# A change to a kernel

A Trainium2 kernel in raw Bass. Each change is traced through the code before it is run; then its result is given, and at the end why.

## The reference

~~~python
import numpy as np
import jax
import jax.numpy as jnp
def _softmax(x, axis=-1):
    return jax.nn.softmax(x, axis=axis)
def _gelu(x):
    return jax.nn.gelu(x, approximate=True)
def _silu(x):
    return jax.nn.silu(x)
def _sigmoid(x):
    return jax.nn.sigmoid(x)
def _layernorm(x, axis=-1, eps=1e-05):
    m = jnp.mean(x, axis=axis, keepdims=True)
    v = jnp.var(x, axis=axis, keepdims=True)
    return (x - m) / jnp.sqrt(v + eps)
def _scatter_add(tgt, idx, src, axis=0):
    return tgt.at[idx].add(src)
def _segment_sum(src, seg, n):
    return jax.ops.segment_sum(src, seg, n)
kernel_name = 'mk_macaron_d1_jaxref_r4_7a5e9a'
def setup_inputs(seed: int=0):
    np.random.seed(seed)
    _w = jnp.asarray
    def _L0_attn_setup():
        import jax, jax.numpy as jnp
        import numpy as np
        DIM = 256
        NUM_HEADS = 16
        DIM_HEAD = DIM // NUM_HEADS
        def _softmax(logits, axis=-1):
            logits = logits - jnp.max(logits, axis=axis, keepdims=True)
            e = jnp.exp(logits)
            return e / jnp.sum(e, axis=axis, keepdims=True)
        key = jax.random.key(seed)
        kx, kq, kk, kv, ko = jax.random.split(key, 5)
        s = 1.0 / np.sqrt(DIM)
        return {'x': jax.random.normal(kx, (4, 512, DIM), dtype=jnp.float32), 'Wq': jax.random.uniform(kq, (DIM, DIM), jnp.float32, -s, s), 'Wk': jax.random.uniform(kk, (DIM, DIM), jnp.float32, -s, s), 'Wv': jax.random.uniform(kv, (DIM, DIM), jnp.float32, -s, s), 'Wo': jax.random.uniform(ko, (DIM, DIM), jnp.float32, -s, s)}
    _L0_attn_in = _L0_attn_setup()
    def _L0_ffn_setup():
        import jax, jax.numpy as jnp
        import numpy as np
        BLOCK = 16
        _GRID = jnp.array([0.0, 0.5, 1.0, 1.5, 2.0, 3.0, 4.0, 6.0], dtype=jnp.float32)
        _MID = jnp.array([0.25, 0.75, 1.25, 1.75, 2.5, 3.5, 5.0], dtype=jnp.float32)
        def fp4_quant_dequant(x):
            shape = x.shape
            xb = x.reshape(shape[:-1] + (shape[-1] // BLOCK, BLOCK))
            scale = jnp.max(jnp.abs(xb), axis=-1, keepdims=True) / 6.0
            scale = jnp.maximum(scale, jnp.float32(1e-12))
            xn = xb / scale
            idx = jnp.searchsorted(_MID, jnp.abs(xn))
            q = _GRID[idx] * jnp.sign(xn) * scale
            return q.reshape(shape)
        def fp4_linear(x, w):
            xq = fp4_quant_dequant(x)
            wq = fp4_quant_dequant(w)
            return jnp.einsum('bsk,nk->bsn', xq, wq)
        key = jax.random.key(seed)
        k1, k2, k3, k4 = jax.random.split(key, 4)
        H, I = (256, 704)
        x = jax.random.normal(k1, (4, 1024, H), dtype=jnp.float32)
        w_gate = jax.random.normal(k2, (I, H), dtype=jnp.float32) * 0.02
        w_up = jax.random.normal(k3, (I, H), dtype=jnp.float32) * 0.02
        w_down = jax.random.normal(k4, (H, I), dtype=jnp.float32) * 0.02
        return {'x': x, 'w_gate': w_gate, 'w_up': w_up, 'w_down': w_down}
    _L0_ffn_in = _L0_ffn_setup()
    _d = {'L0_attn_x': _L0_attn_in['x'], 'L0_attn_Wq': _L0_attn_in['Wq'], 'L0_attn_Wk': _L0_attn_in['Wk'], 'L0_attn_Wv': _L0_attn_in['Wv'], 'L0_attn_Wo': _L0_attn_in['Wo'], 'L0_ffn_w_gate': _L0_ffn_in['w_gate'], 'L0_ffn_w_up': _L0_ffn_in['w_up'], 'L0_ffn_w_down': _L0_ffn_in['w_down']}
    _x0 = _d['L0_attn_x']
    _d['L0_attn_x'] = jax.random.normal(jax.random.fold_in(jax.random.key(seed), 1), (8, 1024, 256), dtype=_x0.dtype)
    del _x0
    return _d
def reference(L0_attn_x, L0_attn_Wq, L0_attn_Wk, L0_attn_Wv, L0_attn_Wo, L0_ffn_w_gate, L0_ffn_w_up, L0_ffn_w_down):
    def _L0_attn_ref(x, Wq, Wk, Wv, Wo):
        import jax, jax.numpy as jnp
        import numpy as np
        DIM = 256
        NUM_HEADS = 16
        DIM_HEAD = DIM // NUM_HEADS
        def _softmax(logits, axis=-1):
            logits = logits - jnp.max(logits, axis=axis, keepdims=True)
            e = jnp.exp(logits)
            return e / jnp.sum(e, axis=axis, keepdims=True)
        B, T, D = x.shape
        H, Dh = (NUM_HEADS, DIM_HEAD)
        q = (x @ Wq.T).reshape(B, T, H, Dh).transpose(0, 2, 1, 3)
        k = (x @ Wk.T).reshape(B, T, H, Dh).transpose(0, 2, 1, 3)
        v = (x @ Wv.T).reshape(B, T, H, Dh).transpose(0, 2, 1, 3)
        scale = Dh ** (-0.5)
        logits = jnp.einsum('bhqd,bhkd->bhqk', q, k) * scale
        causal_mask = jnp.triu(jnp.ones((T, T), dtype=bool), k=1)
        neg = -jnp.finfo(logits.dtype).max
        logits = jnp.where(causal_mask, neg, logits)
        attn = _softmax(logits, axis=-1)
        out = jnp.einsum('bhqk,bhkd->bhqd', attn, v)
        out = out.transpose(0, 2, 1, 3).reshape(B, T, D)
        return out @ Wo.T
    def _L0_ffn_ref(x, w_gate, w_up, w_down):
        import jax, jax.numpy as jnp
        import numpy as np
        BLOCK = 16
        _GRID = jnp.array([0.0, 0.5, 1.0, 1.5, 2.0, 3.0, 4.0, 6.0], dtype=jnp.float32)
        _MID = jnp.array([0.25, 0.75, 1.25, 1.75, 2.5, 3.5, 5.0], dtype=jnp.float32)
        def fp4_quant_dequant(x):
            shape = x.shape
            xb = x.reshape(shape[:-1] + (shape[-1] // BLOCK, BLOCK))
            scale = jnp.max(jnp.abs(xb), axis=-1, keepdims=True) / 6.0
            scale = jnp.maximum(scale, jnp.float32(1e-12))
            xn = xb / scale
            idx = jnp.searchsorted(_MID, jnp.abs(xn))
            q = _GRID[idx] * jnp.sign(xn) * scale
            return q.reshape(shape)
        def fp4_linear(x, w):
            xq = fp4_quant_dequant(x)
            wq = fp4_quant_dequant(w)
            return jnp.einsum('bsk,nk->bsn', xq, wq)
        gate = fp4_linear(x, w_gate)
        y = fp4_linear(x, w_up)
        h = jax.nn.silu(gate) * y
        return fp4_linear(h, w_down)
    x = L0_attn_x
    x = x + 0.5 * _L0_ffn_ref(_layernorm(x, axis=-1), L0_ffn_w_gate, L0_ffn_w_up, L0_ffn_w_down)
    x = x + _L0_attn_ref(_layernorm(x, axis=-1), L0_attn_Wq, L0_attn_Wk, L0_attn_Wv, L0_attn_Wo)
    x = x + 0.5 * _L0_ffn_ref(_layernorm(x, axis=-1), L0_ffn_w_gate, L0_ffn_w_up, L0_ffn_w_down)
    return x
_drawn_inputs = setup_inputs
def setup_inputs(seed=0):
    import zlib
    import numpy as np
    out = dict(_drawn_inputs(seed))
    spreads = {}
    factors = {'L0_attn_Wq': 5.036, 'L0_attn_Wk': 4.892}
    for name, (base, spread) in spreads.items():
        noise = np.random.default_rng([zlib.crc32(name.encode()), seed]).standard_normal(out[name].shape)
        drawn = base * np.exp(spread * noise) if base else spread * noise
        out[name] = jnp.asarray(drawn.astype(out[name].dtype))
    for name, factor in factors.items():
        out[name] = (out[name] * factor).astype(out[name].dtype)
    return out
~~~

## The kernel

This version passes the check below. Parts that the changes do not touch are left out, as marked.

~~~python
import numpy as np
import concourse.bass as bass
from concourse import mybir
from contextlib import ExitStack
F32 = mybir.dt.float32
BF16 = mybir.dt.bfloat16
F32R = mybir.dt.float32r
U32 = mybir.dt.uint32
ALU = mybir.AluOpType
ACT = mybir.ActivationFunctionType
AX = mybir.AxisListType
P = 128
BATCH, SEQ, DIM = 8, 1024, 256
HIDDEN = 704
HEADS, DH = 16, 16
ROWS = BATCH * SEQ
TILES = ROWS // P
# ... lines 18 to 24 left out
CHUNK = 512
# ... lines 26 to 28 left out
MAGIC_SCALE = float(2 ** 22)
# ... lines 30 to 33 left out
GROUPS = HEADS // GROUP
STACK = 6 * DH
STACK_MAX = STACK + 2
VCOLS = DH + 1
VPAD = 32
RING = 4
MASKED = -1.0e30
# ... lines 41 to 44 left out
def spread(ap, n=BLK):
    return ap.unsqueeze(2).broadcast_to([ap.shape[0], ap.shape[1], n])
def passes(a, b):
    return (a[0], b[0]), (a[0], b[1]), (a[1], b[0])
def build(nc, x_in, wq_in, wk_in, wv_in, wo_in, wg_in, wu_in, wd_in, y_out):
    V, S, G, T = nc.vector, nc.scalar, nc.gpsimd, nc.tensor
    top = ExitStack()
    with top:
        def sem(name):
            return top.enter_context(nc.semaphore(name))
        def sb(ctx, name, shape, dt):
            return ctx.enter_context(nc.sbuf_tensor(name, shape, dt))
        gu_ps = top.enter_context(nc.psum_tensor("gu_ps", [P, 3, CHUNK], F32))
        xd_ps = top.enter_context(nc.psum_tensor("xd_ps", [P, CHUNK], F32))
        hT_ps = top.enter_context(nc.psum_tensor("hT_ps", [P, 2, CHUNK], F32))
        av_ps = top.enter_context(nc.psum_tensor("av_ps", [P, 2, CHUNK], F32))
        bank = [gu_ps[:, 0, :], gu_ps[:, 1, :], gu_ps[:, 2, :], xd_ps[:, :]]
        wide = [hT_ps[:, :, :], av_ps[:, :, :]]
        xs = sb(top, "xs", [P, TILES, DIM], F32)
        def split_weight(ctx, name, shape):
            return [sb(ctx, f"{name}_{part}", shape, F32R) for part in ("hi", "lo")]
        wguT = split_weight(top, "wguT", [P, KD, 2 * HIDDEN])
        wdT = split_weight(top, "wdT", [P, KH - 1, DIM])
        assert 2 * LAST_H == P
        wdT_last, wdT_last_hi = (sb(top, n, [P, DIM], F32R) for n in ("wdT_last", "wdT_last_hi"))
        woT = split_weight(top, "woT", [P, KD, DIM])
        ident = sb(top, "ident", [P, P], F32)
        neg_ident = sb(top, "neg_ident", [P, P], F32R)
        ident_bf = sb(top, "ident_bf", [P, P], BF16)
        mask_qk = sb(top, "mask_qk", [P, CHUNK], F32)
        mask_kq = sb(top, "mask_kq", [P, P], BF16)
        minus_half = sb(top, "minus_half", [P, 4], F32)
        eps_tile = sb(top, "eps_tile", [P, 4], F32)
        def group_buffers(ctx, r):
            return (sb(ctx, f"q_stack{r}", [P, GROUP, SEQ], BF16), sb(ctx, f"k_stack{r}", [P, GROUP, SEQ], BF16),
                    sb(ctx, f"v_group{r}", [P, SEQ_TILES, GROUP, VCOLS], F32))
        ring = [group_buffers(top, 0)]
        attn_in = [ring[0][r // 2][:, :, :].bitcast(F32).rearrange("p h t -> p (h t)")[:, r % 2 * KD * CHUNK:(r % 2 + 1) * KD * CHUNK]
                   .rearrange("p (k c) -> p k c", k=KD) for r in range(4)]
        part_max = sb(top, "part_max", [P, GROUP, SEQ_TILES, 2], F32)
        until_qkv = top.enter_context(ExitStack())
# ... lines 86 to 91 left out
        o_rows, inverse_all = (nc.dram_tensor(n, [BATCH * GROUPS, 2 * GROUP, DH, CHUNK], F32, kind="Internal").ap()
# ... lines 93 to 97 left out
        def keep_busy(pe, to, weight, n):
            cols = to.shape[-1]
            for _ in range(n):
                last = T.matmul(to, weight[:, 0:P], weight[:, 0:cols], start=True, stop=True)
# ... lines 102 to 106 left out
        zeroed, consts, negated, w_scaled, w_rec, w_over, w_mag, w_u, w_fp4, w_tp, w_hi, w_rest, w_lo = (
            sem(n) for n in ("w_zeroed", "consts", "negated", "w_scaled", "w_rec", "w_over", "w_mag", "w_u", "w_fp4", "w_tp",
# ... lines 109 to 112 left out
        def weight_prep(ctx):
# ... lines 114 to 165 left out
            def sync(sp):
                sp.wait_ge(zeroed, 1)
                for w, (src, rows) in enumerate(((wg_in, gate_rows), (wu_in, up_rows))):
# ... lines 169 to 176 left out
                for w, src in enumerate((wq_in, wk_in, wv_in, wo_in)):
# ... lines 178 to 186 left out
            def gpsimd(pool, part):
                def over_scale(w, cs):
                    for c in cs:
                        _, v, r, of = piece(w, c)
                        pool.wait_ge(w_rec, w + 1)
                        G.tensor_tensor(blocks(v), blocks(r), spread(rec[:, w, of]), ALU.mult).then_inc(w_over, 1)
                def times_scale(w):
                    for c in range(W_CHUNKS):
                        n, v, r, of = piece(w, c)
                        pool.wait_ge(w_fp4, n + 1)
                        G.tensor_tensor(blocks(r), blocks(v), spread(neg_scale[:, w, of]), ALU.mult).then_inc(w_ready[w], 1)
                if part == 0:
                    G.memset(ident[:], 0.0).then_inc(consts, 1)
                    G.memset(mask_qk[:], 0.0).then_inc(consts, 1)
                    G.memset(mask_kq[:], 0.0).then_inc(consts, 1)
                    G.memset(minus_half[:], -0.5).then_inc(consts, 1)
                    G.memset(eps_tile[:], EPS).then_inc(consts, 1)
                    pool.wait_ge(consts, 5)
                    G.affine_select(out=ident[:], in_=ident[:], compare_op=ALU.not_equal, fill=1.0, base=0,
                                    pattern=[[-1, P]], channel_multiplier=1).then_inc(consts, 1)
                    G.affine_select(out=mask_qk[:], in_=mask_qk[:], compare_op=ALU.is_ge, fill=MASKED, base=CHUNK - P,
                                    pattern=[[-1, CHUNK]], channel_multiplier=1).then_inc(consts, 1)
                    G.affine_select(out=mask_kq[:], in_=mask_kq[:], compare_op=ALU.is_ge, fill=MASKED, base=0,
                                    pattern=[[1, P]], channel_multiplier=-1).then_inc(consts, 1)
                    pool.wait_ge(consts, 6)
                    G.tensor_copy(ident_bf[:], ident[:]).then_inc(consts, 1)
                    over_scale(0, (0, 1, 2))
                if part == 1:
                    over_scale(1, (0,))
                if part == 2:
                    over_scale(1, (1, 2))
                if part == 3:
# ... lines 219 to 221 left out
            def vector(dve, part):
                def scale(w):
# ... lines 224 to 233 left out
                def fp4(w, cs):
                    for c in cs:
                        n, v, _, _ = piece(w, c)
# ... lines 237 to 241 left out
                        V.scalar_tensor_tensor(out=v, in0=av, scalar=MAGIC_FLOOR, in1=u, op0=ALU.max,
                                               op1=ALU.subtract).then_inc(w_fp4, 1)
                if part == 0:
                    V.memset(wdT_last_hi[LAST_H:P, :].bitcast(F32), 0.0)
                    V.memset(gate_rows[:, KH - 1, :], 0.0)
                    V.memset(up_rows[:, KH - 1, :], 0.0).then_inc(zeroed, 1)
                    dve.wait_ge(consts, 6)
                    V.tensor_scalar(neg_ident[:], ident[:], -1.0, None, ALU.mult).then_inc(negated, 1)
                    scale(0)
                    scale(1)
                if part == 1:
                    fp4(0, (0, 1))
                if part == 2:
# ... lines 255 to 261 left out
                if part == 4:
                    scale(2)
                    dve.wait_ge(w_rec, 3)
                    dve.wait_ge(w_ready[0], W_CHUNKS)
                    for c in range(W_CHUNKS):
                        _, v, r, of = piece(2, c)
# ... lines 268 to 270 left out
            def tensor(pe, part):
                def transposes(q):
                    after, turns, _ = groups[q]
                    if after is None:
# ... lines 275 to 281 left out
                    for slot, (src, at, rows) in enumerate(turns):
                        last = T.matmul(ps_of(q)[:, at:at + rows], src, ident[0:rows, 0:rows], is_transpose=True,
                                        start=slot == 0, stop=True, skip_group_check=True)
                    last.then_inc(w_tp, 1)
                def less_high(q):
                    pe.wait_ge(w_hi, q + 1)
                    for rows, at, a, b, high, _, _ in groups[q][2]:
                        last = T.matmul(ps_part(q, rows, at, a, b), neg_ident[:], high, start=False, stop=True,
                                        skip_group_check=True)
                    last.then_inc(w_rest, 1)
                def three(qs):
                    transposes(qs[0])
                    transposes(qs[1])
                    less_high(qs[0])
                    transposes(qs[2])
                    less_high(qs[1])
                    less_high(qs[2])
                if part == 0:
                    pe.wait_ge(consts, 9)
                    pe.wait_ge(negated, 1)
                    three(QKV)
                if part == 5:
                    three(GATE)
                    three(UP)
                    transposes(OUT)
                if part == 6:
# ... lines 308 to 321 left out
            def scalar(act, part):
                def magnitude(w, cs):
                    for c in cs:
                        n, v, _, _ = piece(w, c)
# ... lines 326 to 328 left out
                        S.activation(hT_ps[:, n % 2, :].bitcast(F32R), v, ACT.Abs, scale=MAGIC_SCALE).then_inc(w_mag, 1)
                def high(q):
                    act.wait_ge(w_tp, q + 1)
                    for rows, at, a, b, to, _, _ in groups[q][2]:
                        last = S.copy(to, ps_part(q, rows, at, a, b))
                    last.then_inc(w_hi, 1)
                def low(q):
                    act.wait_ge(w_rest, q + 1)
                    for _, at, a, b, _, to, rows in groups[q][2]:
                        last = S.copy(to, ps_part(q, rows, at, a, b))
                    last.then_inc(w_lo, 1)
                def three(qs):
                    high(qs[0])
                    high(qs[1])
                    low(qs[0])
                    high(qs[2])
                    low(qs[1])
                    low(qs[2])
                if part == 0:
                    act.wait_ge(consts, 5)
                    S.activation(first_table[:, :], minus_half[:, :], ACT.Silu)
                    magnitude(0, (0, 1))
                if part == 1:
                    magnitude(0, (2,))
                if part == 2:
                    magnitude(1, (0, 1, 2))
                if part == 3:
                    three(QKV)
                if part == "first magnitudes":
# ... lines 358 to 364 left out
                if part == "gate 0":
# ... lines 366 to 371 left out
                    S.copy(wdT_last_hi[0:LAST_H, :], wdT_last[0:LAST_H, :].bitcast(F32)).then_inc(w_lo, 1)
# ... lines 373 to 376 left out
        OUT_FIRST = 6
# ... lines 378 to 386 left out
        def output_projection(ctx, last_group):
# ... lines 388 to 394 left out
            def chunks(part):
                if part == 0:
                    return range(OUT_FIRST)
                first = OUT_FIRST + 2 * (part - 1)
# ... lines 399 to 435 left out
            def scalar(act, part):
                def high(c):
                    if c < OUT_CHUNKS:
                        act.wait_ge(a_loaded[c % A_RING], 16 * (c // A_RING + 1))
                        out_done(act, "proj", c - A_RING)
                        S.copy(aT[0][:, c % A_RING, :, :], attn_in[c % A_RING]).then_inc(s["aT_hi"], 1)
# ... lines 442 to 473 left out
        def feed_forward(phase, store, begin=None, end=None, parts=0):
            base = phase * TILES
            s = ffn_sem
            BOTH = ("dscale", "nscale", "rec")
            with ExitStack() as ctx:
# ... lines 479 to 508 left out
                def done(eng, name, i):
                    before = (base + 1) if name not in BOTH else phase * (TILES + 4) + 5
# ... lines 511 to 514 left out
                    eng.wait_ge(s[name], i + before)
                def early(i, first=1):
                    return isinstance(i, int) and first <= i <= 2
                def steps(name, eng, step, finish, each=None):
                    first, last, unroll = 4, TILES - 6, 6
# ... lines 520 to 535 left out
                with nc.Block() as block:
                    @block.vector
                    def _(dve):
# ... lines 539 to 645 left out
                    def _(pool):
# ... lines 647 to 716 left out
                    def _(act):
                        def magnitude_h(i, par):
                            done(act, "g_h", i - 1)
                            done(act, "v_h", i)
                            S.activation(av_h.bitcast(F32R), v_h[:, par, :], ACT.Abs,
                                         scale=MAGIC_SCALE).then_inc(s["av_h"], 1)
                        def xT_high(i, par):
                            done(act, "xT", i)
                            S.copy(xT[0][:, par, :], xT_ps).then_inc(s["xT_hi"], 1)
                        def hT_high(i):
# ... lines 727 to 729 left out
                            S.copy(hT[0][:], hT_flat).then_inc(s["hT_hi"], 1)
                        def finish():
# ... lines 732 to 734 left out
                            S.copy(hT_end[0][:], hT_end_ps).then_inc(s["hT_hi"], 1)
                        def step(i, par):
# ... lines 737 to 739 left out
                            if ok(i):
                                done(act, "h", i - 1)
                                done(act, "gate", i)
                                S.activation(silu[:], gate_ps, ACT.Silu).then_inc(s["silu"], 1)
# ... lines 744 to 748 left out
                            if ok(i + 3):
# ... lines 750 to 752 left out
                                S.activation(av_z.bitcast(F32R), v_z[:, 1 - par, :], ACT.Abs,
                                             scale=MAGIC_SCALE).then_inc(s["av_z"], 1)
# ... lines 755 to 760 left out
                            if ok(i + 5):
                                done(act, "v_z", i + 3)
                                done(act, "shift", i + 5)
                                S.activation(z[:, 1 - par, :], x_tile(i + 5), ACT.Identity, bias=shift[:],
                                             scale=rstd[:]).then_inc(s["z"], 1)
# ... lines 766 to 772 left out
                    def _(pe):
# ... lines 774 to 840 left out
                    def _(sp):
                        begin["sync"](sp)
                        if store:
                            with sp.Fori(0, TILES // 2) as it:
                                sp.wait_ge(s["resid"], it * 2 + (base + 2))
# ... lines 846 to 855 left out
        def fill(sp, b, g):
# ... lines 857 to 1010 left out
        def qkv_scalar(act, c, par, turn):
            s = qkv_sem
            parts, rest, vst = (out_buffers.get(n) for n in ("parts", "rest", "vst"))
            def highs(js):
                for j in js:
                    qkv_part_done(act, "qk", c, j, 4)
                    S.copy(parts[:, par, j, 0, :], qk_ps[j][:, :]).then_inc(s["hi"], 1)
            def middles(js):
                for j in js:
                    qkv_part_done(act, "rest", c, j, 4)
                    S.copy(parts[:, par, j, 1, :], rest[:, par, j, :]).then_inc(s["mid"], 1)
# ... lines 1022 to 1076 left out
        NU = len(UNITS)
        def once(eng, name, n, k):
            value = n + k
            if isinstance(value, int) and value <= 0:
                return
            eng.wait_ge(att_sem[name], value)
        def loaded(eng, b, g):
            eng.wait_ge(stack_loaded[g % RING], b * (16 * LOADS) + 16 * LOADS)
        def max_unit(pe, b, g, u, ps):
            qs, ks, _ = ring[g % RING]
            h0, per, t, c, w = UNITS[u]
            out = ps[:, 0:per * w].rearrange("p (h w) -> p h w", h=per)
            for e in range(per):
                mm = T.matmul(out[:, e, :], qs[0:STACK, h0 + e, t * P:(t + 1) * P],
                              ks[0:STACK, h0 + e, c * CHUNK:c * CHUNK + w],
                              start=True, stop=True)
            mm.then_inc(att_sem["smax"], 1)
        def reduce_unit(dve, b, g, u, ps):
# ... lines 1095 to 1099 left out
            if per == GROUP:
                out = ps[:, :].rearrange("p (h w) -> p h w", h=per)
                V.tensor_tensor(out, out, mask_qk[:, CHUNK - w:CHUNK].unsqueeze(1)
                                .broadcast_to([P, per, w]), ALU.add).then_inc(att_sem["masked"], 1)
# ... lines 1104 to 1121 left out
        for where, count in HEAD_PLAN.items():
# ... lines 1123 to 1136 left out
        def project_qkv():
            s = qkv_sem
            with ExitStack() as ctx:
# ... lines 1140 to 1149 left out
                with nc.Block() as block:
                    @block.vector
                    def _(dve):
                        V.memset(vst_all[:, :, DH:VCOLS], 1.0).then_inc(s["ones"], 1)
                        V.memset(part_max[:], MASKED).then_inc(att_sem["cleared"], 1)
# ... lines 1155 to 1157 left out
                    def _(pool):
                        chunks(lambda *at: qkv_gpsimd(pool, *at))
                    @block.tensor
                    def _(pe):
                        chunks(lambda *at: qkv_tensor(pe, *at))
                    @block.scalar
                    def _(act):
# ... lines 1165 to 1167 left out
                    def _(sp):
# ... lines 1169 to 1180 left out
                        def fill_first():
# ... lines 1182 to 1184 left out
                            fill(sp, 0, 0)
                        chunks(step, fill_first)
        def attention():
            s = att_sem
            NG = BATCH * GROUPS
            STEPS = [[(0, 0)], [(0, 3), (0, 1)], [(0, 2)], [(1, 0)], [(1, 4)], [(1, 1)], [(1, 7), (1, 5)], [(1, 2)],
                     [(1, 6)], [(1, 3)]]
            NS = len(STEPS)
            HALF = 3
# ... lines 1194 to 1196 left out
                at = 0
                for j, t in STEPS[i]:
                    yield j, t, at, columns(j, t)
                    at += columns(j, t)
# ... lines 1201 to 1207 stand in the diff
            for i in turned:
                first = round(NU * seen / sum(widths))
                seen += widths[i]
                units_of[i] = [(2 if i >= MAX_STEP else 1, u) for u in range(first, round(NU * seen / sum(widths)))]
            EARLY = sum(len(units_of[i]) for i in range(MAX_STEP, NS))
# ... lines 1213 to 1219 left out
            for i in range(NS):
                plan[i], left = [], list(units_of[i])
                for part, count in enumerate(SLOTS[len(left)]):
                    plan[i].append(("part", part))
                    for n in range(count):
# ... lines 1225 to 1229 left out
            bank_of = {what: e % BANKS for e, what in enumerate(ENTRIES)}
            FIRST = ([("unit", 0, u) for u in range(HEAD, NU)] + [("unit", 1, u) for u in range(2)] + [("turn_max", 0)]
                     + [("unit", 1, u) for u in range(2, EARLY)])
            first_bank_of = {what: e % BANKS for e, what in enumerate(FIRST)}
            sums = sb(top, "sums", [P, PER_ROW], F32)
            inverse = sb(top, "inverse", [P, PER_ROW], F32)
            o_group = sb(top, "o_group", [P, CHUNK], F32)
            o_inverse = sb(top, "o_inverse", [P, CHUNK], F32)
            o_sb = sb(top, "o_sb", [P, CHUNK], F32)
            LAST = (BATCH - 1, GROUPS - 1)
            def before(b, g):
                if g:
                    return b, g - 1
                return (b - 1, GROUPS - 1) if b else None
            def send_half(sp, b, g, j):
# ... lines 1245 to 1247 left out
                sp.dma_start(sum_rows[n, j, :, :], o_sb[DH:P:VPAD, :]).then_inc(s["o_sent"], 16)
            def load_sums(sp, b, g):
# ... lines 1250 to 1254 left out
                sp.dma_start(o_rows[n, :, :, :], o_all[n, :, :, :].rearrange("j (h r) c -> (j h) r c", r=VPAD)
                             [:, 0:DH, :]).then_inc(s["o_packed"], 16)
# ... lines 1257 to 1261 left out
            def spread_inverse(sp, b, g):
                n = b * GROUPS + g
                sp.wait_ge(s["inverse_sent"], 16 * (n + 1))
                sp.dma_start(inverse_all[n, :, :, :], inverse_rows[n, :, :].unsqueeze(1)
                             .broadcast_to([2 * GROUP, DH, CHUNK])).then_inc(s["inverse_spread"], 16)
# ... lines 1267 to 1278 left out
            def send_out(sp, b, g):
                n = b * GROUPS + g
                once(sp, "ao", n, 1)
                for j in range(2):
                    at = b * SEQ + j * CHUNK
                    sp.dma_start(attn_cols[g * GROUP * DH:(g + 1) * GROUP * DH, at:at + CHUNK],
                                 o_group[j * GROUP * DH:(j + 1) * GROUP * DH, :]).then_inc(ao_stored, 16)
            def divide(pool, b, g):
                n = b * GROUPS + g
                pool.wait_ge(s["o_loaded"], 32 * (n + 1))
                G.tensor_tensor(o_group[:, :], o_group[:, :], o_inverse[:, :], ALU.mult).then_inc(s["ao"], 1)
# ... lines 1290 to 1294 left out
                V.reciprocal(inverse[:, :], sums[:, :]).then_inc(s["inverse"], 1)
            with ExitStack() as ctx:
                row_max = sb(ctx, "row_max", [P, GROUP * SEQ_TILES], F32)
                mT = sb(ctx, "mT", [GROUP * SEQ_TILES, 2, P], BF16)
                for r in range(1, RING):
                    ring.append(group_buffers(ctx, r))
                probs = sb(ctx, "probs", [P, 2, 2, 2, CHUNK], F32)
                diag_scores = sb(ctx, "diag_scores", [P, 2, 2, 2 * P], F32)
                scores = wide
                o_ps, turn_ps = bank[0], bank[1:1 + BANKS]
                max_bank = turn_ps[bank_of["turn_max",]]
                pairs = (("scoresA", "probsA"), ("scoresB", "probsB"))
                def groups(eng, group):
                    for b in range(BATCH):
                        for g in range(GROUPS):
# ... lines 1310 to 1314 left out
                with nc.Block() as block:
                    @block.sync
                    def _(sp):
                        fill(sp, 0, 1)
                        qkv_stored(sp)
                        sp.wait_ge(max_loaded[0], 16)
                        fill(sp, 0, 2)
                        def group(b, g, last):
                            n = b * GROUPS + g
                            prev, nxt = before(b, g), later(b, g, 3, last)
                            if prev:
                                send_half(sp, *prev, 1)
                            if nxt:
                                once(sp, "pv", n * NS, 0)
                                fill(sp, *nxt)
                            if prev and before(*prev):
                                send_out(sp, *before(*prev))
                            send_half(sp, b, g, 0)
                            if prev:
                                load_sums(sp, *prev)
                            if prev:
# ... lines 1336 to 1344 left out
                    def _(pe):
                        def bank_free(b, g, e):
                            e -= BANKS
                            while True:
                                if e < 0:
                                    prev = before(b, g)
                                    if prev is None:
                                        once(pe, "reduced", 0, NU + EARLY)
                                        once(pe, "m_lo", 0, 1)
                                        return
                                    (b, g), e = prev, e + NE
# ... lines 1356 to 1358 left out
                                if kind == "unit" and later(b, g, which[0], last):
                                    once(pe, "reduced", (n + which[0]) * NU, which[1] + 1)
                                    return
                                if kind == "turn_max" and later(b, g, 1, last):
                                    once(pe, "m_lo", n + 1, 1)
                                    return
                                e -= BANKS
                        def turn_max(b, g, ps):
                            once(pe, "mx", b * GROUPS + g, 1)
                            T.transpose(ps[0:GROUP * SEQ_TILES, 0:P], row_max[:], ident[:]).then_inc(s["mT"], 1)
                        def score_head(b, g, i, pair, e):
                            qs, ks, _ = ring[g % RING]
                            n = b * GROUPS + g
                            h = 2 * pair + e
                            if e == 0:
                                once(pe, pairs[pair][1], n * NS, i)
                            for j, t, at, w in pieces(i):
                                mm = T.matmul(scores[pair][:, e, at:at + w], ks[0:STACK_MAX, h, t * P:(t + 1) * P],
                                              qs[0:STACK_MAX, h, (j + 1) * CHUNK - w:(j + 1) * CHUNK],
                                              start=at == 0, stop=True, skip_group_check=True)
                            if on_diag[i] and i not in DIAG:
                                out = scores[pair][:, e, 0:on_diag[i] * P].rearrange("p (n q) -> p n q", q=P)
                                mm = T.matmul(out, ident_bf[:],
                                              mask_kq[:].unsqueeze(1).broadcast_to([P, on_diag[i], P]),
                                              start=False, stop=True, skip_group_check=True)
                            if e == 1:
                                mm.then_inc(s[pairs[pair][0]], 1)
                        def values(b, g, i):
                            vs = ring[g % RING][2]
                            n = b * GROUPS + g
# ... lines 1389 to 1395 stand in the diff
                            for j, t, at, w in pieces(i):
                                for h in range(GROUP):
                                    mm = T.matmul(o_ps[h * VPAD:h * VPAD + VCOLS, CHUNK - w:CHUNK],
                                                  vs[:, t, h, :],
                                                  probs[:, h // 2, i % 2, h % 2, at:at + w],
                                                  start=first, stop=last, skip_group_check=True)
                            mm.then_inc(s["pv"], 1)
                        loaded(pe, 0, 0)
                        for e, (kind, g, *which) in enumerate(FIRST):
                            if e >= BANKS:
                                kind_before, g_before, *which_before = FIRST[e - BANKS]
                                if kind_before == "unit":
                                    once(pe, "reduced", g_before * NU, which_before[0] + 1)
                                else:
                                    once(pe, "m_lo", g_before, 1)
# ... lines 1411 to 1417 left out
                        def group(b, g, last):
                            prev = before(b, g)
                            pe.wait_ge(max_loaded[g % RING], b * 16 + 16)
                            for i in range(NS):
# ... lines 1422 to 1442 left out
                    def _(act):
                        act.wait_ge(s["cleared"], 2)
                        def m_hi(b, g, ps):
                            n = b * GROUPS + g
                            once(act, "mT", n, 1)
                            if not (isinstance(n, int) and n == 0):
                                act.wait_ge(s["m_stored"], n * 16)
                            S.copy(mT[:, 0, :], ps[0:GROUP * SEQ_TILES, 0:P]).then_inc(s["m_hi"], 1)
                        def store_max(b, g):
                            n = b * GROUPS + g
                            once(act, "m_lo", n, 1)
# ... lines 1454 to 1460 left out
                        def copy_out(b, g, j):
                            n = b * GROUPS + g
                            once(act, "pv", n * NS, (HALF, NS)[j])
                            if n or j:
                                act.wait_ge(s["o_sent"], 32 * (2 * n + j))
                            S.copy(o_sb[:, :], o_ps[:, :]).then_inc(s["o_sb"], 1)
# ... lines 1467 to 1469 left out
                        def group(b, g, last):
                            n = b * GROUPS + g
                            prev, nxt = before(b, g), later(b, g, 1, last)
                            for i, w in enumerate(widths):
                                if i == MAX_STEP + 2 and nxt:
                                    store_max(*nxt)
                                if i == MAX_STEP + 3 and nxt:
                                    load_max(*nxt)
                                d = DIAG.index(i) if i in DIAG else None
                                first = 0 if d is None else on_diag[i] * P
                                for pair, (sc, pr) in enumerate(pairs):
                                    once(act, sc, n * NS, i + 1)
                                    once(act, "pv", n * NS, i - 1)
                                    if first:
                                        S.copy(diag_scores[:, pair, :, 0:first],
                                               scores[pair][:, :, 0:first]).then_inc(s["taken"], 1)
# ... lines 1486 to 1496 stand in the diff
                                    copy_out(b, g, 0)
                                if i == MAX_STEP and nxt:
                                    m_hi(*nxt, max_bank)
                        groups(act, group)
                        copy_out(*LAST, 1)
                    @block.gpsimd
                    def _(pool):
                        for r in range(RING):
                            if r == 2:
                                qkv_stored(pool)
                            G.memset(ring[r][1][STACK:STACK_MAX, :, :], -1.0).then_inc(s["filled"], 1)
                        def causal(b, g, d):
                            n = b * GROUPS + g
                            count = on_diag[DIAG[d]]
                            for pair in range(2):
                                once(pool, "taken", n * (2 * len(DIAG)), 2 * d + pair + 1)
                                pool.nop(nofuse=True)
                                block_of = (diag_scores[:, pair, :, 0:count * P]
                                            .rearrange("p h (n q) -> p h n q", q=P))
                                G.affine_select(out=block_of, in_=block_of, compare_op=ALU.is_ge, fill=MASKED, base=0,
# ... lines 1517 to 1527 stand in the diff
                        dve.wait_ge(s["cleared"], 2)
                        def finish_max(b, g):
                            n = b * GROUPS + g
                            once(dve, "reduced", n * NU, NU)
                            once(dve, "mT", n, 0)
                            V.tensor_reduce(row_max[:], part_max[:, :, :, :].rearrange("p h t c -> p (h t) c"),
                                            AX.X, ALU.max).then_inc(s["mx"], 1)
                        def m_lo(b, g, ps):
                            n = b * GROUPS + g
                            once(dve, "m_hi", n, 1)
                            V.tensor_tensor(mT[:, 1, :], ps[0:GROUP * SEQ_TILES, 0:P], mT[:, 0, :],
                                            ALU.subtract).then_inc(s["m_lo"], 1)
                        for e, (kind, g, *which) in enumerate(FIRST):
# ... lines 1541 to 1546 left out
                        def group(b, g, last):
                            prev, nxt = before(b, g), later(b, g, 1, last)
                            for i in range(NS):
# ... lines 1550 to 1589 left out
~~~

## The check

Each version is built for the chip and then run in the instruction-level simulator with its race detector on. The run must end, and the outputs must be finite and agree with the reference within bounds. A version can fail by a data race, a semaphore race, a deadlock, NaN or inf, wrong values, a read of memory that it has not written, or a refusal by the build. The simulator fills memory that was never written with NaN and refuses most reads of bytes that still belong to an earlier tile.

## Change 1, to the kernel above

~~~diff
--- before.py
+++ after.py
@@ -1201,7 +1201,8 @@
             PER_ROW = 2 * GROUP * CHUNK // P
             widths = [sum(columns(j, t) for j, t in step) for step in STEPS]
             on_diag = [sum(t >= 4 * j for j, t in step) for step in STEPS]
-            DIAG = [i for i in range(HALF, NS) if on_diag[i]]
+            DIAG = [i for i in range(NS) if on_diag[i] and i != 1]
+            DIVIDE_STEP = 2
             MAX_STEP = 5
             turned = list(range(MAX_STEP, NS)) + list(range(MAX_STEP))
             units_of, seen = {}, 0
@@ -1389,7 +1390,7 @@
                             for name in ("probsA", "probsB"):
                                 once(pe, name, n * NS, i + 1)
                             if i in DIAG:
-                                once(pe, "diag", n * (2 * len(DIAG)), 2 * DIAG.index(i) + 2)
+                                once(pe, "diag", n * len(DIAG), DIAG.index(i) + 1)
                             first, last = i in (0, HALF), i in (HALF - 1, NS - 1)
                             if first:
                                 once(pe, "o_sb", n * 2, i // HALF)
@@ -1486,11 +1487,9 @@
                                     S.activation(probs[:, pair, i % 2, :, first:w], scores[pair][:, :, first:w],
                                                  ACT.Exp, scale=DH ** -0.5).then_inc(s[pr], 1)
                                 if first:
-                                    for pair in range(2):
-                                        once(act, "causal", n * (2 * len(DIAG)), 2 * d + pair + 1)
-                                        S.activation(probs[:, pair, i % 2, :, 0:first],
-                                                     diag_scores[:, pair, :, 0:first],
-                                                     ACT.Exp, scale=DH ** -0.5).then_inc(s["diag"], 1)
+                                    once(act, "causal", n * (2 * len(DIAG)), 2 * d + 2)
+                                    S.activation(probs[:, :, i % 2, :, 0:first], diag_scores[:, :, :, 0:first],
+                                                 ACT.Exp, scale=DH ** -0.5).then_inc(s["diag"], 1)
                                 if i == 0 and prev:
                                     copy_out(*prev, 1)
                                 if i == HALF:
@@ -1517,11 +1516,13 @@
                                                 pattern=[[0, 2], [0, count], [1, P]], channel_multiplier=-1
                                                 ).then_inc(s["causal"], 1)
                         def group(b, g, last):
+                            prev = before(b, g)
                             for d in range(len(DIAG)):
                                 causal(b, g, d)
-                            if before(b, g):
-                                divide(pool, *before(b, g))
+                                if DIAG[d] == DIVIDE_STEP and prev and before(*prev):
+                                    divide(pool, *before(*prev))
                         groups(pool, group)
+                        divide(pool, *before(*LAST))
                     @block.vector
                     def _(dve):
                         V.memset(o_ps[:, :], 1.0).then_inc(s["cleared"], 1)
~~~

### Trace

1. Hunks in order.
 - Hunk 1: `DIAG` now ranges over all steps with a diagonal except step 1, and `DIVIDE_STEP = 2` is new. Touches every use of `DIAG` and `len(DIAG)`: `score_head`, `values`, ACT `group`, pool `causal` and pool `group`.
 - Hunk 2: the PE wait on `diag` becomes one count per diagonal step.
 - Hunk 3: two exps of the diagonal part, one per pair, become one over both pairs, with one `causal` wait and one `diag` increment. Touches `probs`, `diag_scores`.
 - Hunk 4: pool `divide` moves from the end of group n (for n-1) to inside group n after the step-2 mask (for n-2), plus one `divide` after the loop. Touches `o_group`, `o_inverse`, `ao`, `o_loaded`.

2. Values of `DIAG`. `on_diag` counts t >= 4j: step 0 gives 1, step 1 gives 2, step 2 gives 1, step 3 gives 0, step 4 gives 1, step 6 gives 2, step 8 gives 1, and steps 5, 7, 9 give 0. The old list is [4, 6, 8]; the new one is [0, 2, 4, 6, 8], length 5. `DIVIDE_STEP` 2 is in it at d = 1, so `divide` is reached once per group.

3. Is the causal mask still applied to steps 0, 1 and 2? `if on_diag[i] and i not in DIAG` keeps the PE mask for step 1 only. Steps 0 and 2 go through `S.copy(diag_scores...)` and `affine_select`. `columns` is not printed. The query slice `(j + 1) * CHUNK - w:(j + 1) * CHUNK` puts query t*128 first if w = 512 - 128*t for j = 0, the width that the causal triangle calls for: step 0 then has w = 512 and step 2 has w = 256. The first 128 columns are the diagonal block. The pattern `[1, P]` with `channel_multiplier=-1` keeps q - p >= 0, where p is the key and q the query. The fill is -1e30, and its exp is 0. Masking holds.

4. Could the non-diagonal exp have an empty operand? It takes `first:w`: 128:512 in step 0, 128:256 in step 2, 256:512 in step 6. None is empty, so `s[pr]` still rises each step.

5. Is the merged activation legal and complete? `probs` is [P, 2, 2, 2, 512], so `probs[:, :, i % 2, :, 0:first]` is [P, 2, 2, first], with free steps 2048, 512, 1 in elements. `diag_scores[:, :, :, 0:first]` is [P, 2, 2, first], with steps 512, 256, 1. Shapes agree; there are three free dims besides the partition. The later-dim steps fit the 16-bit limit that the Trainium skill's SBUF page gives, and they stay inside each tensor's row. Both operands are in SBUF. Every byte read was written by the two copies of this step, since both take `0:first`.

6. Counts of `taken`, `causal`, `diag`. Per group, `taken` rises 2 × 5 = 10, `causal` 10, `diag` 5. Pool waits n*10 + 2d + pair + 1 on `taken`: group 0 waits 1, 2, 3 ... 10; group 31 ends at 320. ACT waits n*10 + 2d + 2 on `causal`, which needs both masks of the step. PE waits `n * len(DIAG) + DIAG.index(i) + 1`: step 0 of group 0 waits 1, step 8 waits 5, and group 31 step 8 waits 160, equal to the total. No other printed line waits on these names.

7. Can the single `diag_scores` be overwritten early? ACT copies for step 2 only after its exp of step 0, which itself waited for both masks. Pool's next mask waits the new `taken`. The exp of step 0 and the copy of step 2 are on ACT, which the Trainium skill's PSUM page calls strict FIFO; a FIFO queue alone is not proof of completion. Between them, though, ACT must meet `once(act, "pv", n * NS, 1)`, met by `values` of step 0, and that waited `diag` from the very exp in question. So the step-0 read is finished before step 2's copy. For 8 to the next step 0, the wait is n*NS - 1, meaning steps up to 8 are done; the same closure applies. For 2 to 4, the wait is n*NS + 3, which includes step 2.

8. Can `probs` be overwritten while PE reads it? The merged exp at step i writes parity i % 2. Both pair iterations already waited for pv of step i-2. `values(i)` waits probsA, probsB and `diag`. Ordered both ways.

9. Can `scores` be overwritten before the copy reads it? PE waits `pairs[pair][1]` at n*NS + i, met by the main exp that ACT issues after the copy. That wait names the exp, not the copy. For steps 0 and 2 a further wait exists: `values` waits `diag`, which follows `causal`, which follows `taken` from the copy. Whether PE runs `values(i)` before `score_head(i + 1)` is left out. ACT runs its FIFO in order and the copy is the shorter and earlier of the two reads of the same bank by one engine, so the exp's completion follows the copy's. Closed on ACT's order.

10. Does ACT at step 0 now wait on a pool that waits on ACT? In group 0, pool first passes four memsets and `qkv_stored`, which wait on stores of the preceding phase. Later, the old end-of-group `divide(n-1)` would have stood before the step-0 mask of group n+1; it is gone. At group n, pool comes from `causal(..., 4)` of group n-1 and needs only `taken`. Step 0 opens.

11. Does the moved `divide` close a cycle with SP? Group n, d = 1: pool waits `o_loaded` 32*(n-1), for n-2. SP's group n waits `ao` for n-2 in `send_out(*before(*prev))` ahead of its own loads, so those loads had to be issued in SP's group n-1 in the printed order; their exact lines are left out. SP in group n: `send_half(prev, 1)`, needing ACT's step-0 `copy_out`; `fill`, needing pv n*NS; then `send_out(n-2)`, needing pool after ACT's step-2 copies. ACT reaches step 2 with pv n*NS + 1, that is `values(0)`, needing `o_sb` 2n from `copy_out(prev, 1)`, which waits `o_sent` 32*(2n-1), sent in SP's group n-1. Nothing before ACT step 2 needs SP past `send_out`. SP's next item, `send_half(b, g, 0)`, needs ACT step 3 anyway, so `load_sums` and the reciprocal after it gain no earlier need. Pool's block delays step 4's mask only until SP's group n-1 work lands. No cycle.

12. Which groups get divided? n = 0 and 1 do none; n = 2 divides 0; n = 31 divides 29; the added `divide(pool, *before(*LAST))` does 30. The old code covered 0 to 30, so `ao` reaches the same 31. `LAST` itself was divided elsewhere, in lines left out. `before(*prev)` is already formed by SP.

13. Is `o_group` safe? SP waits `ao` for n-2 in `send_out` before it can load n-1, so the load cannot meet the divide. The guard between the store's read and that load is in left-out, unaltered lines, and the SP order is not changed.

14. Weighing. Mask coverage, all three counts, buffer reuse and the divide's place close. The riskiest new access is the step-2 copy into the single `diag_scores`, closed by `once(act, "pv", n * NS, i - 1)` through the `diag` wait in `values`. The moved `divide` is next, closed by SP's group n-1 loads. No fault stands; the forecast is a pass.

Verdict before the run: it passes the check (chance of passing: 88 in 100).

### Result

The version passed the check. It also gave the right result on a Trainium2 chip.

## Why change 1 passed

A near version produced NaN or inf:

~~~text
NonfiniteError: dt.float32@hT_ps_set:[[1024, 128], [1, 1024]]_acted has 2 nonfinite elements, 0.00152587890625%
~~~

From that version to this one (the hunks that bear on the fault; 6 others are left out):

~~~diff
--- before.py
+++ after.py
@@ -1195,6 +1202,6 @@
             widths = [sum(columns(j, t) for j, t in step) for step in STEPS]
             on_diag = [sum(t >= 4 * j for j, t in step) for step in STEPS]
-            DIVIDE_STEP = 4
-            DIAG = [i for i in range(NS) if on_diag[i]]
+            DIAG = [i for i in range(NS) if on_diag[i] and i != 1]
+            DIVIDE_STEP = 2
             MAX_STEP = 5
             turned = list(range(MAX_STEP, NS)) + list(range(MAX_STEP))
@@ -1294,4 +1301,5 @@
                     ring.append(group_buffers(ctx, r))
                 probs = sb(ctx, "probs", [P, 2, 2, 2, CHUNK], F32)
+                diag_scores = sb(ctx, "diag_scores", [P, 2, 2, 2 * P], F32)
                 scores = wide
                 o_ps, turn_ps = bank[0], bank[1:1 + BANKS]
@@ -1370,4 +1378,9 @@
                                               qs[0:STACK_MAX, h, (j + 1) * CHUNK - w:(j + 1) * CHUNK],
                                               start=at == 0, stop=True, skip_group_check=True)
+                            if on_diag[i] and i not in DIAG:
+                                out = scores[pair][:, e, 0:on_diag[i] * P].rearrange("p (n q) -> p n q", q=P)
+                                mm = T.matmul(out, ident_bf[:],
+                                              mask_kq[:].unsqueeze(1).broadcast_to([P, on_diag[i], P]),
+                                              start=False, stop=True, skip_group_check=True)
                             if e == 1:
                                 mm.then_inc(s[pairs[pair][0]], 1)
@@ -1464,9 +1477,18 @@
                                 if i == MAX_STEP + 3 and nxt:
                                     load_max(*nxt)
+                                d = DIAG.index(i) if i in DIAG else None
+                                first = 0 if d is None else on_diag[i] * P
                                 for pair, (sc, pr) in enumerate(pairs):
                                     once(act, sc, n * NS, i + 1)
                                     once(act, "pv", n * NS, i - 1)
-                                    S.activation(probs[:, pair, i % 2, :, 0:w], scores[pair][:, :, 0:w],
+                                    if first:
+                                        S.copy(diag_scores[:, pair, :, 0:first],
+                                               scores[pair][:, :, 0:first]).then_inc(s["taken"], 1)
+                                    S.activation(probs[:, pair, i % 2, :, first:w], scores[pair][:, :, first:w],
                                                  ACT.Exp, scale=DH ** -0.5).then_inc(s[pr], 1)
+                                if first:
+                                    once(act, "causal", n * (2 * len(DIAG)), 2 * d + 2)
+                                    S.activation(probs[:, :, i % 2, :, 0:first], diag_scores[:, :, :, 0:first],
+                                                 ACT.Exp, scale=DH ** -0.5).then_inc(s["diag"], 1)
                                 if i == 0 and prev:
                                     copy_out(*prev, 1)
@@ -1483,21 +1505,23 @@
                                 qkv_stored(pool)
                             G.memset(ring[r][1][STACK:STACK_MAX, :, :], -1.0).then_inc(s["filled"], 1)
-                        def causal(b, g, i):
+                        def causal(b, g, d):
                             n = b * GROUPS + g
-                            count = on_diag[i]
-                            for pair, (_, pr) in enumerate(pairs):
-                                once(pool, pr, n * NS, i + 1)
+                            count = on_diag[DIAG[d]]
+                            for pair in range(2):
+                                once(pool, "taken", n * (2 * len(DIAG)), 2 * d + pair + 1)
                                 pool.nop(nofuse=True)
-                                block_of = (probs[:, pair, i % 2, :, 0:count * P]
+                                block_of = (diag_scores[:, pair, :, 0:count * P]
                                             .rearrange("p h (n q) -> p h n q", q=P))
-                                G.affine_select(out=block_of, in_=block_of, compare_op=ALU.is_ge, fill=0.0, base=0,
+                                G.affine_select(out=block_of, in_=block_of, compare_op=ALU.is_ge, fill=MASKED, base=0,
                                                 pattern=[[0, 2], [0, count], [1, P]], channel_multiplier=-1
                                                 ).then_inc(s["causal"], 1)
                         def group(b, g, last):
-                            for i in DIAG:
-                                causal(b, g, i)
-                                if i == DIVIDE_STEP and before(b, g):
-                                    divide(pool, *before(b, g))
+                            prev = before(b, g)
+                            for d in range(len(DIAG)):
+                                causal(b, g, d)
+                                if DIAG[d] == DIVIDE_STEP and prev and before(*prev):
+                                    divide(pool, *before(*prev))
                         groups(pool, group)
+                        divide(pool, *before(*LAST))
                     @block.vector
                     def _(dve):
~~~

The change could most easily have broken by letting an unmasked score reach `ACT.Exp`. The row maximum is taken after `mask_qk` is added (the add is printed only for `per == GROUP`), so it ignores keys after the query. A score above the diagonal may therefore exceed that maximum without limit, and its exponential may overflow.

Here the main exponential reads only `first:w`. The diagonal goes through `S.copy(diag_scores...)` and `affine_select(..., fill=MASKED)`. Its exponential waits `once(act, "causal", n * (2 * len(DIAG)), 2 * d + 2)`, both pairs' masks. Step 1, outside `DIAG`, gets its mask from the `ident_bf` matmul. A masked entry becomes exp(-2.5e29) = 0.

The near version ran `ACT.Exp` on `scores[pair][:, :, 0:w]` and masked `probs` afterwards with `fill=0.0`. The message names `hT_ps`, which is `scores[0]`, with 1024 elements in each of 128 partitions, so w = 512. Two nonfinite elements of 131072 are the printed 0.00152587890625%. Likely steps are 0, 1, 4 or 6, which have w = 512 and a diagonal; the message does not name one.

The rule comes from the message and code: the checker refuses a nonfinite result of `ACT.Exp`. The later select would have replaced it by 0, so a wrong output on a chip is doubtful (not run).

The trace in hindsight. The forecast was right. Step 3 decided it by following the mask into the exponential, though it never said that an unmasked score could overflow there. Step 7 correctly closed reuse of `diag_scores` through `pv` and `diag`.

Step 9 is false in "the copy is the shorter": at steps 2 and 8, w = 256 and `first` = 128, so copy and exponential both take 128 columns per head; at step 6 both take 256. Its closing "Closed on ACT's order" holds without that clause: PE waits for the exponential's increment, and ACT issues the copy before the exponential.

Steps 11 and 13 rested partly on left-out load lines. The pass settles those doubts for the simulator; the stated chip run gave the right result.

To carry over. When a softmax maximum excludes masked keys and the causal mask is moved or split, check for every diagonal step that the mask reaches the score before the exponential: a select afterwards can leave a nonfinite intermediate that this checker refuses.
